# A change to a kernel

A Trainium2 kernel in raw Bass. Each change is traced through the code before it is run; then its result is given, and at the end why.

## The inputs

From the reference program:

~~~python
kernel_name = 'mk_prb_d1_jaxref_r4_178fbd'
_drawn_inputs = setup_inputs
def setup_inputs(seed: int=0):
    np.random.seed(seed)
    _w = jnp.asarray
    def _L0_attn_setup():
        import jax, jax.numpy as jnp
        import numpy as np
        B, T, DM = (4, 512, 256)
        H, DK, DV = (16, 64, 64)
        key = jax.random.key(seed)
        ks = jax.random.split(key, 6)
        s = 0.02
        x = jax.random.normal(ks[0], (B, T, DM), dtype=jnp.float32)
        Wq = jax.random.normal(ks[1], (H, DM, DK), dtype=jnp.float32) * s
        Wk = jax.random.normal(ks[2], (H, DM, DK), dtype=jnp.float32) * s
        Wv = jax.random.normal(ks[3], (H, DM, DV), dtype=jnp.float32) * s
        Wo = jax.random.normal(ks[4], (H * DV, DM), dtype=jnp.float32) * s
        bo = jnp.zeros((DM,), dtype=jnp.float32)
        return {'x': x, 'Wq': Wq, 'Wk': Wk, 'Wv': Wv, 'Wo': Wo, 'bo': bo}
    _L0_attn_in = _L0_attn_setup()
    def _L0_ffn_setup():
        import jax, jax.numpy as jnp
        import numpy as np
        B, S, D = (2, 512, 256)
        I = 128
        E = 16
        TOP_K = 2
        def _mlp(x, wg, wu, wd):
            return jnp.einsum('bsi,id->bsd', jax.nn.silu(x @ wg) * (x @ wu), wd)
        key = jax.random.key(seed)
        ks = jax.random.split(key, 10)
        sc_d = 1.0 / np.sqrt(D)
        sc_i = 1.0 / np.sqrt(I)
        return {'x': jax.random.normal(ks[0], (B, S, D), dtype=jnp.float32), 'gate_w': jax.random.normal(ks[1], (D, E), dtype=jnp.float32) * sc_d, 'gate_b': jnp.zeros((E,), dtype=jnp.float32), 'shared_wg': jax.random.normal(ks[2], (D, I), dtype=jnp.float32) * sc_d, 'shared_wu': jax.random.normal(ks[3], (D, I), dtype=jnp.float32) * sc_d, 'shared_wd': jax.random.normal(ks[4], (I, D), dtype=jnp.float32) * sc_i, 'experts_wg': jax.random.normal(ks[5], (E, D, I), dtype=jnp.float32) * sc_d, 'experts_wu': jax.random.normal(ks[6], (E, D, I), dtype=jnp.float32) * sc_d, 'experts_wd': jax.random.normal(ks[7], (E, I, D), dtype=jnp.float32) * sc_i}
    _L0_ffn_in = _L0_ffn_setup()
    _d = {'L0_attn_x': _L0_attn_in['x'], 'L0_attn_Wq': _L0_attn_in['Wq'], 'L0_attn_Wk': _L0_attn_in['Wk'], 'L0_attn_Wv': _L0_attn_in['Wv'], 'L0_attn_Wo': _L0_attn_in['Wo'], 'L0_attn_bo': _L0_attn_in['bo'], 'L0_ffn_gate_w': _L0_ffn_in['gate_w'], 'L0_ffn_gate_b': _L0_ffn_in['gate_b'], 'L0_ffn_shared_wg': _L0_ffn_in['shared_wg'], 'L0_ffn_shared_wu': _L0_ffn_in['shared_wu'], 'L0_ffn_shared_wd': _L0_ffn_in['shared_wd'], 'L0_ffn_experts_wg': _L0_ffn_in['experts_wg'], 'L0_ffn_experts_wu': _L0_ffn_in['experts_wu'], 'L0_ffn_experts_wd': _L0_ffn_in['experts_wd']}
    _x0 = _d['L0_attn_x']
    _d['L0_attn_x'] = jax.random.normal(jax.random.fold_in(jax.random.key(seed), 1), (16, 512, 256), dtype=_x0.dtype)
    del _x0
    return _d
def setup_inputs(seed=0):
    import zlib
    import numpy as np
    out = dict(_drawn_inputs(seed))
    spreads = {'L0_attn_bo': (0.0, 0.379), 'L0_ffn_gate_b': (0.0, 0.1)}
    factors = {'L0_attn_Wq': 8.0, 'L0_attn_Wk': 8.0, 'L0_attn_Wv': 5.061, 'L0_attn_Wo': 5.084}
    for name, (base, spread) in spreads.items():
        noise = np.random.default_rng([zlib.crc32(name.encode()), seed]).standard_normal(out[name].shape)
        drawn = base * np.exp(spread * noise) if base else spread * noise
        out[name] = jnp.asarray(drawn.astype(out[name].dtype))
    for name, factor in factors.items():
        out[name] = (out[name] * factor).astype(out[name].dtype)
    return out
~~~

## The kernel

This version passes the check below. Parts that the changes do not touch are left out, as marked.

~~~python
from contextlib import ExitStack
import numpy as np
import concourse.bass as bass
from concourse import mybir
F32 = mybir.dt.float32
F32R = mybir.dt.float32r
BF16 = mybir.dt.bfloat16
I32 = mybir.dt.int32
ALU = mybir.AluOpType
ACT = mybir.ActivationFunctionType
AX = mybir.AxisListType
P = 128
B, T, D = 16, 512, 256
H, DK = 16, 64
E, FF = 16, 128
KD = D // P
QT = T // P
NTOK = B * T
TT = NTOK // P
PAIRS = H // 2
HALVES = 2
HI, LO = 0, 1
SCALE = DK ** -0.5
EPS = 1e-5
MASKED = -1e30
SLOT_TILE = 256
SUB = SLOT_TILE // P
SLOT_TILES = 2 * NTOK // SLOT_TILE + E
SLOTS = SLOT_TILES * SLOT_TILE
WPART = KD * FF
WROW = 3 * WPART
PASSES = ((HI, HI), (LO, HI), (HI, LO))
START = 1
DMA = 16
def gate_cols(k):
    return slice(k * FF, (k + 1) * FF)
def up_cols(k):
    return slice(WPART + k * FF, WPART + (k + 1) * FF)
DOWN_COLS = slice(2 * WPART, 3 * WPART)
def wait_apart(eng, semaphore, value, begun):
    value = eng.to_reg(value)
    eng.wait_ge(begun, 1)
    eng.wait_ge(semaphore, value)
def stage_a(nc, ins, dram, keep):
    begun = keep["begun"]
    with ExitStack() as ctx:
        def sb(name, shape, dt=F32):
            return ctx.enter_context(nc.sbuf_tensor("a_" + name, shape, dt))
        def pb(name, shape, dt=F32):
            return ctx.enter_context(nc.psum_tensor("a_" + name, shape, dt))
        def sem(name):
            return ctx.enter_context(nc.semaphore("a_" + name))
# ... lines 53 to 78 left out
        before = sb("before", [P, P], BF16)
# ... lines 80 to 126 left out
        ZERO_PARTS = SLOTS * D // (P * 2048)
# ... lines 128 to 146 left out
        with nc.Block() as block:
# ... lines 148 to 185 left out
            def _(pool):
                for counter in (xn_done, xt_ready, lg_out, lt_out, *xnt_stored, *xn_stored, lo_done):
                    pool.sem_inc(counter, START)
                pool.memset(begun_at[:, :], 0.0).then_inc(begun, 1)
                pool.memset(gate_w[:, :, :], 0.0).then_inc(made, 1)
                pool.memset(zeros[:, :], 0.0).then_inc(zeroed, 1)
                pool.memset(eps[:, :], EPS).then_inc(made, 1)
                pool.memset(ones[:, :], 1.0).then_inc(made, 1)
                pool.memset(ones_b[:, :], 1.0).then_inc(made, 1)
                pool.memset(before[:, :], 1.0).then_inc(made, 1)
                pool.memset(ident[:, :], 0.0).then_inc(made, 1)
                pool.memset(keep["mask"][:, :], 0.0).then_inc(made, 1)
                pool.wait_ge(made, 7)
                pool.affine_select(out=before[:, :], in_=before[:, :], compare_op=ALU.is_gt, fill=0.0, base=0,
                                   pattern=[[1, P]], channel_multiplier=-1).then_inc(made, 1)
                pool.affine_select(out=ident[:, :], in_=ident[:, :], compare_op=ALU.not_equal, fill=1.0, base=0,
                                   pattern=[[-1, P]], channel_multiplier=1).then_inc(made, 1)
                pool.affine_select(out=keep["mask"][:, T - P:T], in_=keep["mask"][:, T - P:T], compare_op=ALU.is_ge,
                                   fill=MASKED, base=0, pattern=[[-1, P]], channel_multiplier=1).then_inc(made, 1)
                pool.iota(rank_i[:, :], pattern=[[-1, E]], base=E, channel_multiplier=0).then_inc(made, 1)
                pool.iota(tile_i[:, :], pattern=[[SLOT_TILE, SLOT_TILES]], base=0, channel_multiplier=0).then_inc(made, 1)
                pool.iota(row_i[:, :], pattern=[[0, 1]], base=0, channel_multiplier=1).then_inc(made, 1)
                for n, (_, view, parts) in enumerate(loads):
                    pool.wait_ge(stage_hi, n + 1)
                    src = view if len(parts[HI].shape) == 3 else view.rearrange("p (j h) d -> p j h d", h=2)
                    pool.tensor_tensor(parts[LO], src, parts[HI].bitcast(F32), ALU.subtract).then_inc(stage_used, 1)
                pool.wait_ge(shared_hi, 1)
                pool.tensor_tensor(shared[:, LO, :], shared_in[:, :], shared[:, HI, :].bitcast(F32), ALU.subtract
                                   ).then_inc(shared_split, 1)
# ... lines 215 to 272 left out
                def normalise(b, loads, r, free):
                    dve.wait_ge(std_done, b + 1)
                    dve.reciprocal(rstd[r][:, :], std[r][:, :]).then_inc(rstd_done, 1)
                    dve.wait_ge(rstd_done, b + 1)
                    dve.wait_ge(xn_stored[r], START + (loads - 1) * DMA)
                    if free is not None:
                        dve.wait_ge(xt_ready, free)
                    for q in range(QT):
                        last = dve.tensor_scalar(xn[r][:, q, :], x_in[r][:, q, :], mean_var[r][:, q, 0:1],
                                                 rstd[r][:, q:q + 1], ALU.subtract, ALU.mult)
                    last.then_inc(xn_done, 1)
# ... lines 284 to 364 left out
            def _(pe):
                pe.wait_ge(made, MADE)
                pe.wait_ge(gw_split, 1)
                with pe.Fori(0, B // 2) as g:
                    for r in range(2):
                        b = g * 2 + r
# ... lines 371 to 393 left out
                for n in range(2):
                    pe.matmul(xt_ps[0][:, n, :], before[:, :], flat[:, n * T:(n + 1) * T], start=True, stop=True)
                    last = pe.matmul(xt_ps[1][:, n, :], ones_b[:, :], flat[:, n * T:(n + 1) * T], start=True, stop=True)
                last.then_inc(rank_ready, 1)
MADE = 13
def stage_b(nc, ins, dram, keep):
    begun = keep["begun"]
    with ExitStack() as ctx:
        def sb(name, shape, dt=F32):
            return ctx.enter_context(nc.sbuf_tensor("b_" + name, shape, dt))
        def pb(name, shape, dt=F32):
            return ctx.enter_context(nc.psum_tensor("b_" + name, shape, dt))
        def sem(name):
            return ctx.enter_context(nc.semaphore("b_" + name))
        DEEP = 4
# ... lines 409 to 435 left out
        SCATTERS = 2 * QT
        def batches(eng, step):
            with eng.Fori(0, B // DEEP - 1) as g:
                for r in range(DEEP):
                    step(g * DEEP + r, g, r, lambda a: True)
            for r in range(DEEP):
                step(B - DEEP + r, B // DEEP - 1, r, lambda a, r=r: r + a < DEEP)
        def round_of(g, r, ahead):
            return g + (r + ahead) // DEEP
        with nc.Block() as block:
            @block.sync
            def _(sp):
# ... lines 448 to 453 left out
                def pack(expert):
                    for n, name in enumerate(("wg", "wu", "wd")):
                        to = dram["experts"][bass.ds(expert, 2), :, n * WPART:(n + 1) * WPART]
                        src = ins["L0_ffn_experts_" + name][bass.ds(expert, 2), :, :]
                        for k in range(KD if n < 2 else 1):
                            part = (to[:, :, k * FF:(k + 1) * FF], src[:, k * P:(k + 1) * P, :]) if n < 2 else (to, src)
                            sp.dma_start(*part).then_inc(packed, DMA)
                def step(b, g, r, there):
# ... lines 462 to 484 left out
            def _(pool):
                for counter in (gu_ready, hidden_done, base_done, y_ready, *base_stored, xt_done):
                    pool.sem_inc(counter, START)
                with pool.Fori(0, B // DEEP) as g:
                    for r in range(DEEP):
                        wait_apart(pool, rows_loaded[r], (g + 1) * DMA, begun)
                        wait_apart(pool, placed, (g * DEEP + r + 1) * 2, begun)
                        for q in range(QT):
                            for n in range(2):
                                pool.indirect_dma_start(
                                    out=dram["queued"][:, :],
                                    out_offset=bass.IndirectOffsetOnAxis(ap=place[r][:, n, q:q + 1], axis=0),
                                    in_=rows[r][:, q, :], in_offset=None,
                                    bounds_check=SLOTS - 1, oob_is_err=False).then_inc(queued[r], DMA)
                for r in range(DEEP):
                    pool.wait_ge(queued[r], B // DEEP * SCATTERS * DMA)
            @block.tensor
            def _(pe):
                def transposes(b, g, r):
                    pe.wait_ge(rows_loaded[r], (g + 1) * DMA)
                    pe.wait_ge(xt_done, START + b * KD)
                    for k in range(KD):
                        for q in range(QT):
                            last = pe.transpose(xt_ps[:, k, q * P:(q + 1) * P], rows[r][:, q, k * P:(k + 1) * P],
                                                ident[:, :])
                        last.then_inc(xt_ready, 1)
                def step(b, g, r, there):
                    pe.wait_ge(xt_done, START + (b + 1) * KD)
                    pe.wait_ge(hidden_done, START + b)
                    for to, cols in ((gate_ps[r % 2], gate_cols), (up_ps[r % 2], up_cols)):
                        n = 0
                        for k in range(KD):
                            for wa, xb in PASSES:
                                n += 1
                                last = pe.matmul(to[:, :], w[:, wa, cols(k)], xt[r % 2][:, xb, k, :], start=(n == 1),
                                                 stop=(n == KD * len(PASSES)))
                    last.then_inc(gu_ready, 1)
                    if there(1):
                        transposes(b + 1, round_of(g, r, 1), (r + 1) % DEEP)
                    pe.wait_ge(hs_done, b + 1)
                    pe.wait_ge(base_done, START + b)
                    for q in range(QT):
                        for n, (ha, wb) in enumerate(PASSES):
                            last = pe.matmul(y_ps[:, q, :], hs[r % 2][:, ha, q * P:(q + 1) * P], w[:, wb, DOWN_COLS],
                                             start=(n == 0), stop=(n == len(PASSES) - 1))
                    last.then_inc(y_ready, 1)
                transposes(0, 0, 0)
                batches(pe, step)
            @block.scalar
            def _(act):
                def split_xt(b, r):
                    for k in range(KD):
                        act.wait_ge(xt_ready, b * KD + k + 1)
                        act.activation(xt[r % 2][:, HI, k, :], xt_ps[:, k, :], ACT.Copy).then_inc(xt_hi, 1)
                def step(b, g, r, there):
                    act.wait_ge(gu_ready, START + b + 1)
                    act.activation(tanh[:, :], gate_ps[r % 2][:, :], ACT.Tanh, scale=0.5).then_inc(tanh_done, 1)
                    if there(1):
                        split_xt(b + 1, r + 1)
                    act.wait_ge(hidden_done, START + b + 1)
                    act.wait_ge(y_ready, START + b)
                    act.activation(hs[r % 2][:, HI, :], hidden[r % 2][:, :], ACT.Copy).then_inc(hs_hi, 1)
                split_xt(0, 0)
                batches(act, step)
            @block.vector
            def _(dve):
                def look_up(b, g, r):
                    dve.wait_ge(rows_loaded[r], (g + 1) * DMA)
                    for n in range(2):
                        dve.tensor_copy(place[r][:, n, :], keep["slot"][n][:, bass.ds(b * QT, QT)]).then_inc(placed, 1)
# ... lines 555 to 559 left out
                def step(b, g, r, there):
                    if there(2):
                        look_up(b + 2, round_of(g, r, 2), (r + 2) % DEEP)
                    dve.wait_ge(tanh_done, b + 1)
                    dve.scalar_tensor_tensor(gated[:, :], tanh[:, :], 1.0, gate_ps[r % 2][:, :], ALU.add, ALU.mult
# ... lines 565 to 584 left out
                dve.wait_ge(bo_loaded, DMA)
                look_up(0, 0, 0)
                look_up(1, 0, 1)
                split_xt(0, 0)
                batches(dve, step)
def stage_c(nc, dram, keep):
    begun = keep["begun"]
    with ExitStack() as ctx:
        def sb(name, shape, dt=F32):
            return ctx.enter_context(nc.sbuf_tensor("c_" + name, shape, dt))
        def pb(name, shape, dt=F32):
            return ctx.enter_context(nc.psum_tensor("c_" + name, shape, dt))
        def sem(name):
            return ctx.enter_context(nc.semaphore("c_" + name))
        DEEP = 4
        FETCH = 6
# ... lines 601 to 623 left out
        ROUNDS = SLOT_TILES // DEEP
        def ticks(eng, before, tick):
            for t in range(-before, 0):
                tick(t, -1, t % DEEP, lambda a, t=t: t + a >= 0)
            with eng.Fori(0, ROUNDS - 2) as g:
                for r in range(DEEP):
                    tick(g * DEEP + r, g, r, lambda a: True)
            for t in range(SLOT_TILES - 2 * DEEP, SLOT_TILES):
                tick(t, t // DEEP, t % DEEP, lambda a, t=t: t + a < SLOT_TILES)
        def round_of(g, r, ahead):
            return g + (r + ahead) // DEEP
        with nc.Block() as block:
            @block.sync
            def _(sp):
                def load(t, r):
                    sp.dma_start(x[r][:, :, :], dram["queued"][bass.ds(t * SLOT_TILE, SLOT_TILE), :]
                                 .rearrange("(s p) d -> p s d", p=P)).then_inc(x_loaded[r], DMA)
                def tick(t, g, r, there):
                    if there(FETCH):
                        wait_apart(sp, xt_ready, START + t + FETCH - DEEP + 1, begun)
                        load(t + FETCH, (r + FETCH) % DEEP)
                    wait_apart(sp, y_done, START + t + 1, begun)
                    sp.dma_start(dram["routed"][bass.ds(t * SLOT_TILE, SLOT_TILE), :]
                                 .rearrange("(s p) d -> p s d", p=P), y[r][:, :, :]).then_inc(y_stored[r], DMA)
                for t in range(FETCH):
                    if t >= DEEP:
                        sp.wait_ge(xt_ready, START + t - DEEP + 1)
                    load(t, t % DEEP)
                ticks(sp, 0, tick)
                for r in range(DEEP):
                    sp.wait_ge(y_stored[r], START + ROUNDS * DMA)
            @block.gpsimd
            def _(pool):
                for counter in (xt_ready, gu_ready, y_ready, xt_done, hidden_done, y_done, down_split, *y_stored, w_split):
                    pool.sem_inc(counter, START)
                def gather(t, r):
                    wait_apart(pool, row_done, t + 1, begun)
                    pool.indirect_dma_start(
                        out=w_in[r][:, :], out_offset=None, in_=dram["experts"].rearrange("e p n -> (e p) n"),
                        in_offset=bass.IndirectOffsetOnAxis(ap=row[r][:, 0:1], axis=0),
                        bounds_check=E * P - 1, oob_is_err=False).then_inc(w_loaded[r], DMA)
                def split(t, r):
                    wait_apart(pool, w_hi, t + 1, begun)
                    cols = slice(0, 2 * WPART)
                    pool.tensor_tensor(w[r][:, LO, cols], w_in[r][:, cols], w[r][:, HI, cols].bitcast(F32), ALU.subtract
                                       ).then_inc(w_split, 1)
                def tick(t, g, r, there):
                    if there(3):
                        split(t + 3, (r + 3) % DEEP)
                    if there(FETCH):
                        wait_apart(pool, w_split, START + t + 3, begun)
                        wait_apart(pool, down_split, START + t + 3, begun)
                        gather(t + FETCH, (r + FETCH) % DEEP)
                for r in range(DEEP):
                    gather(r, r)
                for r in range(3):
                    split(r, r)
                    if r + DEEP < FETCH:
                        wait_apart(pool, w_split, START + r + 1, begun)
                        wait_apart(pool, down_split, START + r + 1, begun)
                        gather(r + DEEP, r)
                ticks(pool, 0, tick)
            @block.tensor
# ... lines 687 to 756 left out
            def _(dve):
                def look_up(t, r):
                    dve.tensor_copy(row[r][:, :], keep["weight_row"][:, bass.ds(t, 1)]).then_inc(row_done, 1)
                def tick(t, g, r, there):
                    if there(0) and there(FETCH):
                        dve.wait_ge(w_loaded[(r + 2) % DEEP], (round_of(g, r, 2) + 1) * DMA)
                        look_up(t + FETCH, (r + FETCH) % DEEP)
                    if there(2):
                        dve.wait_ge(xt_hi, t + 3)
# ... lines 766 to 785 left out
                for t in range(FETCH):
                    if t >= DEEP:
                        dve.wait_ge(w_loaded[t % DEEP], DMA)
                    look_up(t, t % DEEP)
                for t in range(3):
                    split_down(t, t)
                ticks(dve, 2, tick)
def stage_d(nc, dram, keep, out):
    begun = keep["begun"]
    with ExitStack() as ctx:
        def sb(name, shape, dt=F32):
            return ctx.enter_context(nc.sbuf_tensor("d_" + name, shape, dt))
        def sem(name):
            return ctx.enter_context(nc.semaphore("d_" + name))
# ... lines 800 to 819 left out
        def bank(name):
            return ctx.enter_context(nc.psum_tensor("d_" + name, [P, T], F32))
# ... lines 822 to 836 left out
        norm_done = sem("norm_done")
        t_ready = [sem(f"t_ready{h}") for h in range(2)]
        t_out = [sem(f"t_out{h}") for h in range(2)]
        o_ready, o_hi, o_out = sem("o_ready"), sem("o_hi"), sem("o_out")
        placed, gathered, shared_out = sem("placed"), sem("gathered"), sem("shared_out")
        weighted, first_added, routed_added = sem("weighted"), sem("first_added"), sem("routed_added")
        out_d = out.rearrange("b (q p) d -> b p q d", p=P)
        vp_loaded = [sem(f"vp_loaded{r}") for r in range(2)]
        k_copied = [sem(f"k_copied{r}") for r in range(2)]
        V_GROUPS = 2 * QT
        T_FIRST = V_GROUPS // 2
        M = 2
        OUT_VIA = (M, 1, 0, M)
        T_USES = [QT * PAIRS + V_GROUPS // 2 + OUT_VIA.count(h) for h in range(2)]
        PROJ = 2 * PAIRS
        M_USES = PROJ + QT // 2
        M_OUTS = 2 * PROJ + QT // 2
        M_FIRST = 4
        GATHERS = 2 * QT
        K_COLS = [max(2 * P, (i + 1) * P) for i in range(QT)]
        def unit(b, jp, r):
            return b * PAIRS + jp * 2 + r
        def head_half(h):
            return slice(h * DK, (h + 1) * DK)
        with nc.Block() as block:
            @block.sync
            def _(sp):
                def load_weights(which, pair):
                    sp.dma_start(w_pair[which][:, :, :, :].rearrange("p s k n -> p (s k n)").bitcast(F32),
                                 keep["wqk"][:, bass.ds(pair, 1), which, :, :, :].rearrange("p j s k n -> p (j s k n)").bitcast(F32)
                                 ).then_inc(w_loaded[which], DMA)
                def load_xnt(batch):
                    for k in range(KD):
                        sp.dma_start(xnt[:, :, k, :].bitcast(F32), dram["xnt"][bass.ds(batch, 1)].rearrange(
                            "b p (a k t) -> (b p) a k t", a=HALVES, k=KD)[:, :, k, :]).then_inc(xnt_loaded[k], DMA)
                def load_v_pair(pair, r):
                    sp.dma_start(vp[:, r, :, :], v[:, :, bass.ds(pair * P, P)]).then_inc(vp_loaded[r], DMA)
                def copy_keys(r):
                    for h in range(2):
# ... lines 876 to 886 left out
                sp.wait_ge(m_ready, 3)
                load_weights(1, 2)
                sp.wait_ge(m_ready, 4)
                load_weights(0, 2)
                sp.wait_ge(m_hi, 6)
                copy_keys(1)
                for h in range(2):
                    sp.wait_ge(t_out[h], T_FIRST)
                load_v_pair(0, 0)
                with sp.Fori(0, B) as b:
                    def load_v(un, r):
                        wait_apart(sp, o_ready, START + b * PAIRS + un, begun)
                        load_v_pair(un + 1, 1 - r)
                    def load_keys(un, pair):
                        wait_apart(sp, m_ready, M_FIRST + b * M_USES + un * 2 + 1, begun)
                        load_weights(1, pair)
                    def copy_split_keys(un, r):
                        wait_apart(sp, m_hi, 2 * M_FIRST + (b * PAIRS + un) * 4 + 2, begun)
                        copy_keys(r)
                    def load_queries(un, pair):
                        wait_apart(sp, m_ready, M_FIRST + b * M_USES + un * 2 + 2, begun)
                        load_weights(0, pair)
                    wait_apart(sp, m_out, b * M_OUTS + 2 * M_FIRST, begun)
                    wait_apart(sp, t_out[1], b * T_USES[1] + T_FIRST, begun)
                    sp.dma_start(base[:, :, :], dram["base"][bass.ds(b, 1)].rearrange("b p q d -> (b p) q d")
                                 ).then_inc(base_loaded, DMA)
                    with sp.Fori(0, PAIRS // 2 - 2) as jp:
                        for r in range(2):
                            un = jp * 2 + r
# ... lines 916 to 925 left out
                    copy_split_keys(PAIRS - 3, 1)
                    wait_apart(sp, m_ready, M_FIRST + b * M_USES + (PAIRS - 3) * 2 + 2, begun)
                    load_xnt((b + 1) & (B - 1))
                    load_weights(0, 0)
                    load_v(PAIRS - 2, 0)
                    load_keys(PAIRS - 2, 1)
                    copy_split_keys(PAIRS - 2, 0)
                    load_queries(PAIRS - 2, 1)
                    load_keys(PAIRS - 1, 2)
                    copy_split_keys(PAIRS - 1, 1)
                    load_queries(PAIRS - 1, 2)
                    for h in range(2):
                        wait_apart(sp, t_out[h], b * T_USES[h] + QT * PAIRS + 2 * T_FIRST, begun)
                    load_v_pair(0, 0)
                    wait_apart(sp, t_out[1], (b + 1) * T_USES[1] + T_FIRST, begun)
                    wait_apart(sp, m_out, (b + 1) * M_OUTS + 2 * M_FIRST, begun)
                    sp.dma_start(out_d[bass.ds(b, 1)].rearrange("b p q d -> (b p) q d"), summed[:, :, :]
                                 ).then_inc(stored, DMA)
                sp.wait_ge(stored, START + B * DMA)
                sp.wait_ge(vp_loaded[0], (B * PAIRS // 2 + 1) * DMA)
                sp.wait_ge(vp_loaded[1], B * PAIRS // 2 * DMA)
                for r in range(2):
                    sp.wait_ge(k_copied[r], (B * PAIRS // 2 + 1) * 2 * DMA)
                sp.wait_ge(w_loaded[0], (B * PAIRS + 3) * DMA)
                sp.wait_ge(w_loaded[1], (B * PAIRS + 3) * DMA)
            @block.tensor
            def _(pe):
                def project(which, loaded, before, xnts=None):
                    pe.wait_ge(w_loaded[which], loaded)
                    if before is not None:
                        pe.wait_ge(m_hi, before[0])
                        pe.wait_ge(m_out, before[1])
                    n = 0
                    for k in range(KD):
                        if xnts is not None:
                            pe.wait_ge(xnt_loaded[k], xnts * DMA)
                        for wa, xb in PASSES:
# ... lines 963 to 966 left out
                def scores(r, i, outs, before):
                    if outs is not None:
                        pe.wait_ge(m_out, outs[0])
                        pe.wait_ge(k_copied[r], outs[1])
                    for h in range(2):
                        if before is not None:
                            pe.wait_ge(s_out, before * 2 + h + 1)
                        cols = K_COLS[i]
                        for hl in range(HALVES):
                            last = pe.matmul(s_ps[i % 2][h][:, 0:cols], qs[r][h][:, i * P:(i + 1) * P],
                                             ks[r][h][hl][:, 0:cols], start=(hl == 0), stop=(hl == 1))
                        last.then_inc(s_ready, 1)
                def transposes(i, step_no, uses):
                    for h in range(2):
                        pe.wait_ge(norm_done, step_no * 2 + h + 1)
                        pe.wait_ge(t_out[h], uses[h])
                        for j in range(i + 1):
                            last = pe.transpose(t_ps[h][:, j * P:(j + 1) * P], probs[i][h][:, j * P:(j + 1) * P], ident[:, :])
                        last.then_inc(t_ready[h], 1)
                def weigh(r, i, u, uses, copied):
                    if i == 0:
                        pe.wait_ge(o_out, START + u)
                        pe.wait_ge(vp_loaded[r], copied)
                    for h in range(2):
                        pe.wait_ge(t_out[h], uses[h] + 1)
                    for j in range(i + 1):
                        for h in range(2):
                            last = pe.matmul(o_ps[head_half(h), i * P:(i + 1) * P], vp[:, r, j, head_half(h)],
                                             probs_t[h][i % 2][:, j, :], start=(j == 0), stop=(j == i))
                    if i == QT - 1:
                        last.then_inc(o_ready, 1)
                def project_v(first_uses):
                    for g in range(V_GROUPS):
                        tok, half = divmod(g, 2)
                        if first_uses is not None:
                            pe.wait_ge(t_out[half], first_uses[half] + tok)
                        elif tok:
                            pe.wait_ge(t_out[half], tok)
                        n = 0
                        for k in range(KD):
                            for xa, wb in PASSES:
                                n += 1
                                last = pe.matmul(t_ps[half][:, :], xnt[:, xa, k, tok * P:(tok + 1) * P],
                                                 wv[:, wb, k, half * T:(half + 1) * T], start=(n == 1),
                                                 stop=(n == KD * len(PASSES)))
                        last.then_inc(t_ready[half], 1)
                def project_out(b, t_uses, outs):
                    for q, via in enumerate(OUT_VIA):
                        if via == M:
                            to, ready = m_ps, m_ready
                            pe.wait_ge(m_out, outs + OUT_VIA[:q].count(M))
                        else:
                            to, ready = t_ps[via], t_ready[via]
                            pe.wait_ge(t_out[via], t_uses[via])
                        for j in range(PAIRS):
                            if j == PAIRS - 1 and q == 0:
                                pe.wait_ge(o_out, START + (b + 1) * PAIRS)
                            elif j == 0 and q == 0:
                                pe.wait_ge(o_out, START + (b + 1) * PAIRS - 1)
                            for n, (oa, wb) in enumerate(PASSES):
                                last = pe.matmul(to[:, 0:D], out_t[oa][:, j, q * P:(q + 1) * P], wo[:, wb, j, :],
                                                 start=(j == 0 and n == 0),
                                                 stop=(j == PAIRS - 1 and n == len(PASSES) - 1))
                        last.then_inc(ready, 1)
                for k in range(KD):
                    pe.wait_ge(xnt_loaded[k], DMA)
                project_v(None)
                project(1, DMA, None)
                project(0, DMA, (2, 2))
                pe.wait_ge(cleared, 2)
                project(1, 2 * DMA, (4, 4))
                project(0, 2 * DMA, (6, 6))
                scores(0, 0, (4, 2 * DMA), None)
                scores(0, 1, None, None)
                scores(0, 2, None, 0)
                with pe.Fori(0, B) as b:
                    with pe.Fori(0, PAIRS // 2) as jp:
                        for r in range(2):
                            un = jp * 2 + r
                            u = unit(b, jp, r)
                            his = 2 * M_FIRST + b * 2 * PROJ + un * 4
                            outs = 2 * M_FIRST + b * M_OUTS + un * 4
                            def uses(i):
                                return [T_FIRST + b * T_USES[h] + un * QT + i for h in range(2)]
                            for i in range(QT):
                                transposes(i, u * QT + i, uses(i))
                                if i == 0:
                                    scores(r, QT - 1, None, u * QT + 1)
                                else:
                                    scores(1 - r, i - 1, (outs, (b * (PAIRS // 2) + jp + 1 + r) * 2 * DMA) if i == 1 else None,
                                           u * QT + i + 1)
                                if i == 0:
                                    project(1, (u + 3) * DMA, (his, outs), b + 1 + ((un + 2) >> 3))
                                if i:
                                    weigh(r, i - 1, u, uses(i - 1), (b * (PAIRS // 2) + jp + 1) * DMA)
                                if i == 2:
                                    project(0, (u + 3) * DMA, (his + 2, outs + 2))
                            weigh(r, QT - 1, u, uses(QT - 1), None)
                    v_uses = [T_FIRST + b * T_USES[h] + QT * PAIRS for h in range(2)]
                    project_v(v_uses)
                    project_out(b, [uses + T_FIRST for uses in v_uses], 2 * M_FIRST + b * M_OUTS + 2 * PROJ)
            @block.scalar
            def _(act):
                def split_keys(r, ready):
                    act.wait_ge(m_ready, ready)
                    for h in range(2):
                        act.activation(ks[r][h][HI][head_half(h), :], m_ps[head_half(h), :], ACT.Copy).then_inc(m_hi, 1)
                def split_queries(r, ready):
                    act.wait_ge(m_ready, ready)
                    for h in range(2):
                        act.activation(qs[r][h][head_half(h), :], m_ps[head_half(h), :], ACT.Copy).then_inc(m_hi, 1)
                def exponentials(i, step_no):
                    act.wait_ge(bias_done, step_no + 1)
                    for h in range(2):
                        part = probs[i][h][:, 0:(i + 1) * P]
                        act.activation(part, part, ACT.Exp, bias=bias[i][:, h:h + 1], scale=SCALE,
                                       accum_out=total[i][:, h:h + 1]).then_inc(exp_done, 1)
                def take_v(copied, ready):
                    for r in range(2) if copied is not None else ():
                        act.wait_ge(vp_loaded[r], copied)
                    for tok in range(QT):
                        act.wait_ge(t_ready[0], ready + tok + 1)
                        act.activation(v[:, tok, 0:T], t_ps[0][:, :], ACT.Copy).then_inc(t_out[0], 1)
                take_v(None, 0)
                split_keys(0, 1)
                split_queries(0, 2)
                split_keys(1, 3)
                split_queries(1, 4)
                for i in range(2):
                    exponentials(i, i)
                with act.Fori(0, B) as b:
                    with act.Fori(0, PAIRS // 2) as jp:
                        for r in range(2):
                            u = unit(b, jp, r)
                            for i in range(QT):
                                act.wait_ge(t_ready[0], T_FIRST + b * T_USES[0] + (jp * 2 + r) * QT + i + 1)
                                act.activation(probs_t[0][i % 2][:, 0:i + 1, :], t_ps[0][:, 0:(i + 1) * P].rearrange(
                                    "p (j n) -> p j n", n=P), ACT.Copy).then_inc(t_out[0], 1)
                                ready = M_FIRST + b * M_USES + (jp * 2 + r) * 2
                                if i == 1:
                                    split_keys(r, ready + 1)
                                if i == 3:
                                    split_queries(r, ready + 2)
                                exponentials((i + 2) % QT, u * QT + i + 2)
                            act.wait_ge(o_ready, START + u + 1)
                            act.activation(out_t[HI][:, bass.ds(jp * 2 + r, 1), :].rearrange("p a t -> p (a t)"),
                                           o_ps[:, :], ACT.Copy).then_inc(o_hi, 1)
                    take_v((b + 1) * (PAIRS // 2) * DMA, T_FIRST + b * T_USES[0] + QT * PAIRS)
            @block.vector
            def _(dve):
                def split_keys(r, his):
                    for h in range(2):
                        dve.wait_ge(m_hi, his + h + 1)
                        dve.tensor_tensor(ks[r][h][LO][head_half(h), :], m_ps[head_half(h), :],
                                          ks[r][h][HI][head_half(h), :].bitcast(F32), ALU.subtract).then_inc(m_out, 1)
                def split_queries(r, his):
                    for h in range(2):
                        dve.wait_ge(m_hi, his + h + 1)
                        dve.tensor_tensor(qs[r][h][head_half(1 - h), :], m_ps[head_half(h), :],
                                          qs[r][h][head_half(h), :].bitcast(F32), ALU.subtract).then_inc(m_out, 1)
# ... lines 1127 to 1137 left out
                def invert(i, step_no):
                    dve.wait_ge(exp_done, step_no * 2 + 2)
                    dve.reciprocal(inverse[i][:, :], total[i][:, :]).then_inc(inverse_done, 1)
                def take_v(copied, ready):
                    for r in range(2) if copied is not None else ():
                        dve.wait_ge(vp_loaded[r], copied)
                    for tok in range(QT):
                        dve.wait_ge(t_ready[1], ready + tok + 1)
                        dve.tensor_copy(v[:, tok, T:2 * T], t_ps[1][:, :]).then_inc(t_out[1], 1)
                def look_up(batch):
                    for n in range(2):
                        dve.tensor_copy(place[:, n, :], keep["slot"][n][:, bass.ds(batch * QT, QT)]).then_inc(placed, 1)
                look_up(0)
                take_v(None, 0)
                split_keys(0, 0)
                split_queries(0, 2)
                split_keys(1, 4)
                split_queries(1, 6)
                for i in range(3):
                    maxima(i, i)
                for i in range(2):
                    invert(i, i)
                with dve.Fori(0, B) as b:
                    with dve.Fori(0, PAIRS // 2) as jp:
                        for r in range(2):
                            u = unit(b, jp, r)
                            for i in range(QT):
                                dve.wait_ge(t_ready[1], T_FIRST + b * T_USES[1] + (jp * 2 + r) * QT + i + 1)
                                dve.tensor_copy(probs_t[1][i % 2][:, 0:i + 1, :], t_ps[1][:, 0:(i + 1) * P].rearrange(
                                    "p (j n) -> p j n", n=P)).then_inc(t_out[1], 1)
                                if i == 1:
                                    split_keys(r, 2 * M_FIRST + u * 4)
                                if i == 3:
                                    split_queries(r, 2 * M_FIRST + u * 4 + 2)
                                if i in (0,):
                                    maxima((i + 3) % QT, u * QT + i + 3,
                                           lambda: invert((i + 2) % QT, u * QT + i + 2))
                                else:
                                    maxima((i + 3) % QT, u * QT + i + 3)
                                    invert((i + 2) % QT, u * QT + i + 2)
                            dve.wait_ge(o_hi, u + 1)
                            dve.tensor_tensor(out_t[LO][:, bass.ds(jp * 2 + r, 1), :].rearrange("p a t -> p (a t)"),
                                              o_ps[:, :], out_t[HI][:, bass.ds(jp * 2 + r, 1), :].rearrange(
                                                  "p a t -> p (a t)").bitcast(F32), ALU.subtract).then_inc(o_out, 1)
                    dve.wait_ge(routed_added, START + b)
                    for n in range(2):
                        dve.tensor_copy(share[:, n, :], keep["weight"][n][:, bass.ds(b * QT, QT)]).then_inc(shared_out, 1)
                    dve.wait_ge(gathered, (b + 1) * GATHERS * DMA)
                    look_up((b + 1) & (B - 1))
                    take_v((b + 1) * (PAIRS // 2) * DMA, T_FIRST + b * T_USES[1] + QT * PAIRS)
                    dve.wait_ge(routed_added, START + b + 1)
                    dve.wait_ge(stored, START + b * DMA)
                    for q, via in enumerate(OUT_VIA):
                        if via == M:
                            dve.wait_ge(m_ready, M_FIRST + (b + 1) * M_USES - OUT_VIA[q + 1:].count(M))
                        else:
                            dve.wait_ge(t_ready[via], T_FIRST + (b + 1) * T_USES[via])
                        dve.tensor_tensor(summed[:, q, :], (m_ps if via == M else t_ps[via])[:, 0:D], base[:, q, :],
                                          ALU.add).then_inc(m_out if via == M else t_out[via], 1)
            @block.gpsimd
            def _(pool):
                for counter in (o_out, o_ready, stored, routed_added):
                    pool.sem_inc(counter, START)
                def gather(nth):
                    wait_apart(pool, placed, (nth + 1) * 2, begun)
                    for q in range(QT):
                        for n in range(2):
                            pool.indirect_dma_start(
                                out=routed[:, n, q, :], out_offset=None, in_=dram["routed"][:, :],
                                in_offset=bass.IndirectOffsetOnAxis(ap=place[:, n, q:q + 1], axis=0),
                                bounds_check=SLOTS - 1, oob_is_err=False).then_inc(gathered, DMA)
                gather(0)
                def normalise(i, step_no):
                    wait_apart(pool, inverse_done, step_no + 1, begun)
                    for h in range(2):
                        part = probs[i][h][:, 0:(i + 1) * P]
                        pool.tensor_scalar(part, part, inverse[i][:, h:h + 1], 1.0, ALU.mult, ALU.mult).then_inc(norm_done, 1)
                for r in range(2):
                    for h in range(2):
                        last = pool.memset(ks[r][h][LO][head_half(1 - h), :].bitcast(F32), 0.0)
                    last.then_inc(cleared, 1)
                normalise(0, 0)
                with pool.Fori(0, B) as b:
                    with pool.Fori(0, PAIRS // 2) as jp:
                        for r in range(2):
                            for i in range(QT):
                                normalise((i + 1) % QT, unit(b, jp, r) * QT + i + 1)
                    wait_apart(pool, shared_out, (b + 1) * 2, begun)
                    wait_apart(pool, base_loaded, (b + 1) * DMA, begun)
                    wait_apart(pool, gathered, (b + 1) * GATHERS * DMA, begun)
                    for n in range(2):
                        for q in range(QT):
                            last = pool.tensor_scalar(routed[:, n, q, :], routed[:, n, q, :], share[:, n, q:q + 1], 1.0,
                                                      ALU.mult, ALU.mult)
                        last.then_inc(weighted, 1)
                    wait_apart(pool, weighted, (b + 1) * 2, begun)
                    pool.tensor_tensor(base[:, :, :], base[:, :, :], routed[:, 0, :, :], ALU.add).then_inc(first_added, 1)
                    wait_apart(pool, first_added, b + 1, begun)
                    pool.tensor_tensor(base[:, :, :], base[:, :, :], routed[:, 1, :, :], ALU.add).then_inc(routed_added, 1)
                    wait_apart(pool, routed_added, START + b + 1, begun)
                    gather(b + 1)
                pool.wait_ge(gathered, (B + 1) * GATHERS * DMA)
def program(nc, ins, out):
    with ExitStack() as ctx:
        def sb(name, shape, dt=F32):
            return ctx.enter_context(nc.sbuf_tensor(name, shape, dt))
        dram = {
            "xn": nc.dram_tensor("xn_rows", [B, P, QT, D], F32).ap(),
            "xnt": nc.dram_tensor("xnt_split", [B, P, HALVES * KD * T], F32).ap(),
            "base": nc.dram_tensor("base_rows", [B, P, QT, D], F32).ap(),
            "experts": nc.dram_tensor("expert_rows", [E, P, WROW], F32).ap(),
            "queued": nc.dram_tensor("queued_rows", [SLOTS, D], F32).ap(),
            "routed": nc.dram_tensor("routed_rows", [SLOTS, D], F32).ap(),
        }
        keep = {
            "begun": ctx.enter_context(nc.semaphore("begun")),
# ... lines 1254 to 1267 left out
NAMES = ["L0_attn_x", "L0_attn_Wq", "L0_attn_Wk", "L0_attn_Wv", "L0_attn_Wo", "L0_attn_bo", "L0_ffn_gate_w",
         "L0_ffn_gate_b", "L0_ffn_shared_wg", "L0_ffn_shared_wu", "L0_ffn_shared_wd", "L0_ffn_experts_wg",
         "L0_ffn_experts_wu", "L0_ffn_experts_wd"]
def kernel(**inputs):
    import concourse.bacc as bacc
    from concourse.bass_utils import run_bass_kernel_spmd
    nc = bacc.Bacc("TRN2", target_bir_lowering=False, num_devices=1)
    arrays, ins = {}, {}
    for name in NAMES:
        a = np.ascontiguousarray(inputs[name])
        arrays[f"in_{name}"] = a
        ins[name] = nc.dram_tensor(f"in_{name}", a.shape, mybir.dt.from_np(a.dtype), kind="ExternalInput").ap()
    out = nc.dram_tensor("out_0", (B, T, D), F32, kind="ExternalOutput").ap()
    program(nc, ins, out)
    result = run_bass_kernel_spmd(nc, [arrays], core_ids=[0])
    return result.results[0]["out_0"]
~~~

## The check

Each version is built for the chip and then run in the instruction-level simulator with its race detector on. The run must end, and the outputs must be finite and agree with the reference within bounds. A version can fail by a data race, a semaphore race, a deadlock, NaN or inf, wrong values, a read of memory that it has not written, or a refusal by the build. The simulator fills memory that was never written with NaN and refuses most reads of bytes that still belong to an earlier tile. The race detector takes semaphore waits and drains, with what follows from them, as order. Queue order serves between TensorE's matmuls and transposes, except in the row-tile case below; on another engine it does not order a compute instruction's write after an earlier compute instruction's read, whatever the distance. It also counts as data races, when nothing orders them, two engines on one PSUM bank and 32-partition quadrant, reads included; two matmuls from different row tiles of one tiling mode into one bank and quadrant; and two Pool instructions in which different Q7 cores both read or both write the same 16 partitions, the cores being counted from each operand's start partition. A wait on an engine's compute instruction covers its earlier compute instructions. Most reads of SBUF or PSUM bytes last written under another tensor's name are refused, padding included.

## Change 1, to the kernel above

~~~diff
--- before.py
+++ after.py
@@ -858,6 +858,8 @@
             return b * PAIRS + jp * 2 + r
         def head_half(h):
             return slice(h * DK, (h + 1) * DK)
+        def v_uses_of(last):
+            return 0 if last else T_FIRST
         with nc.Block() as block:
             @block.sync
             def _(sp):
@@ -893,7 +895,7 @@
                 for h in range(2):
                     sp.wait_ge(t_out[h], T_FIRST)
                 load_v_pair(0, 0)
-                with sp.Fori(0, B) as b:
+                def batch(b, last):
                     def load_v(un, r):
                         wait_apart(sp, o_ready, START + b * PAIRS + un, begun)
                         load_v_pair(un + 1, 1 - r)
@@ -934,15 +936,19 @@
                     load_keys(PAIRS - 1, 2)
                     copy_split_keys(PAIRS - 1, 1)
                     load_queries(PAIRS - 1, 2)
-                    for h in range(2):
-                        wait_apart(sp, t_out[h], b * T_USES[h] + QT * PAIRS + 2 * T_FIRST, begun)
-                    load_v_pair(0, 0)
-                    wait_apart(sp, t_out[1], (b + 1) * T_USES[1] + T_FIRST, begun)
+                    if not last:
+                        for h in range(2):
+                            wait_apart(sp, t_out[h], b * T_USES[h] + QT * PAIRS + 2 * T_FIRST, begun)
+                        load_v_pair(0, 0)
+                    wait_apart(sp, t_out[1], (b + 1) * T_USES[1] + v_uses_of(last), begun)
                     wait_apart(sp, m_out, (b + 1) * M_OUTS + 2 * M_FIRST, begun)
                     sp.dma_start(out_d[bass.ds(b, 1)].rearrange("b p q d -> (b p) q d"), summed[:, :, :]
                                  ).then_inc(stored, DMA)
+                with sp.Fori(0, B - 1) as b:
+                    batch(b, False)
+                batch(B - 1, True)
                 sp.wait_ge(stored, START + B * DMA)
-                sp.wait_ge(vp_loaded[0], (B * PAIRS // 2 + 1) * DMA)
+                sp.wait_ge(vp_loaded[0], B * PAIRS // 2 * DMA)
                 sp.wait_ge(vp_loaded[1], B * PAIRS // 2 * DMA)
                 for r in range(2):
                     sp.wait_ge(k_copied[r], (B * PAIRS // 2 + 1) * 2 * DMA)
@@ -1039,7 +1045,7 @@
                 scores(0, 0, (4, 2 * DMA), None)
                 scores(0, 1, None, None)
                 scores(0, 2, None, 0)
-                with pe.Fori(0, B) as b:
+                def batch(b, last):
                     with pe.Fori(0, PAIRS // 2) as jp:
                         for r in range(2):
                             un = jp * 2 + r
@@ -1063,8 +1069,12 @@
                                     project(0, (u + 3) * DMA, (his + 2, outs + 2))
                             weigh(r, QT - 1, u, uses(QT - 1), None)
                     v_uses = [T_FIRST + b * T_USES[h] + QT * PAIRS for h in range(2)]
-                    project_v(v_uses)
-                    project_out(b, [uses + T_FIRST for uses in v_uses], 2 * M_FIRST + b * M_OUTS + 2 * PROJ)
+                    if not last:
+                        project_v(v_uses)
+                    project_out(b, [uses + v_uses_of(last) for uses in v_uses], 2 * M_FIRST + b * M_OUTS + 2 * PROJ)
+                with pe.Fori(0, B - 1) as b:
+                    batch(b, False)
+                batch(B - 1, True)
             @block.scalar
             def _(act):
                 def split_keys(r, ready):
@@ -1094,7 +1104,7 @@
                 split_queries(1, 4)
                 for i in range(2):
                     exponentials(i, i)
-                with act.Fori(0, B) as b:
+                def batch(b, last):
                     with act.Fori(0, PAIRS // 2) as jp:
                         for r in range(2):
                             u = unit(b, jp, r)
@@ -1111,7 +1121,11 @@
                             act.wait_ge(o_ready, START + u + 1)
                             act.activation(out_t[HI][:, bass.ds(jp * 2 + r, 1), :].rearrange("p a t -> p (a t)"),
                                            o_ps[:, :], ACT.Copy).then_inc(o_hi, 1)
-                    take_v((b + 1) * (PAIRS // 2) * DMA, T_FIRST + b * T_USES[0] + QT * PAIRS)
+                    if not last:
+                        take_v((b + 1) * (PAIRS // 2) * DMA, T_FIRST + b * T_USES[0] + QT * PAIRS)
+                with act.Fori(0, B - 1) as b:
+                    batch(b, False)
+                batch(B - 1, True)
             @block.vector
             def _(dve):
                 def split_keys(r, his):
@@ -1157,7 +1171,7 @@
                     maxima(i, i)
                 for i in range(2):
                     invert(i, i)
-                with dve.Fori(0, B) as b:
+                def batch(b, last):
                     with dve.Fori(0, PAIRS // 2) as jp:
                         for r in range(2):
                             u = unit(b, jp, r)
@@ -1182,18 +1196,22 @@
                     dve.wait_ge(routed_added, START + b)
                     for n in range(2):
                         dve.tensor_copy(share[:, n, :], keep["weight"][n][:, bass.ds(b * QT, QT)]).then_inc(shared_out, 1)
-                    dve.wait_ge(gathered, (b + 1) * GATHERS * DMA)
-                    look_up((b + 1) & (B - 1))
-                    take_v((b + 1) * (PAIRS // 2) * DMA, T_FIRST + b * T_USES[1] + QT * PAIRS)
+                    if not last:
+                        dve.wait_ge(gathered, (b + 1) * GATHERS * DMA)
+                        look_up(b + 1)
+                        take_v((b + 1) * (PAIRS // 2) * DMA, T_FIRST + b * T_USES[1] + QT * PAIRS)
                     dve.wait_ge(routed_added, START + b + 1)
                     dve.wait_ge(stored, START + b * DMA)
                     for q, via in enumerate(OUT_VIA):
                         if via == M:
                             dve.wait_ge(m_ready, M_FIRST + (b + 1) * M_USES - OUT_VIA[q + 1:].count(M))
                         else:
-                            dve.wait_ge(t_ready[via], T_FIRST + (b + 1) * T_USES[via])
+                            dve.wait_ge(t_ready[via], (b + 1) * T_USES[via] + v_uses_of(last))
                         dve.tensor_tensor(summed[:, q, :], (m_ps if via == M else t_ps[via])[:, 0:D], base[:, q, :],
                                           ALU.add).then_inc(m_out if via == M else t_out[via], 1)
+                with dve.Fori(0, B - 1) as b:
+                    batch(b, False)
+                batch(B - 1, True)
             @block.gpsimd
             def _(pool):
                 for counter in (o_out, o_ready, stored, routed_added):
@@ -1217,7 +1235,7 @@
                         last = pool.memset(ks[r][h][LO][head_half(1 - h), :].bitcast(F32), 0.0)
                     last.then_inc(cleared, 1)
                 normalise(0, 0)
-                with pool.Fori(0, B) as b:
+                def batch(b, last):
                     with pool.Fori(0, PAIRS // 2) as jp:
                         for r in range(2):
                             for i in range(QT):
@@ -1234,9 +1252,13 @@
                     pool.tensor_tensor(base[:, :, :], base[:, :, :], routed[:, 0, :, :], ALU.add).then_inc(first_added, 1)
                     wait_apart(pool, first_added, b + 1, begun)
                     pool.tensor_tensor(base[:, :, :], base[:, :, :], routed[:, 1, :, :], ALU.add).then_inc(routed_added, 1)
-                    wait_apart(pool, routed_added, START + b + 1, begun)
-                    gather(b + 1)
-                pool.wait_ge(gathered, (B + 1) * GATHERS * DMA)
+                    if not last:
+                        wait_apart(pool, routed_added, START + b + 1, begun)
+                        gather(b + 1)
+                with pool.Fori(0, B - 1) as b:
+                    batch(b, False)
+                batch(B - 1, True)
+                pool.wait_ge(gathered, B * GATHERS * DMA)
 def program(nc, ins, out):
     with ExitStack() as ctx:
         def sb(name, shape, dt=F32):
~~~

### Trace

1. The hunks in order, all in stage_d.
 - New helper `v_uses_of(last)`: 0 or T_FIRST.
 - sync: `Fori(0, B)` becomes `batch(b, last)`, run by `Fori(0, B - 1)` and once with b = 15. The last trip drops the waits on `t_out[h]` and `load_v_pair(0, 0)`; its store wait on `t_out[1]` and the closing `vp_loaded[0]` wait change.
 - tensor: same split; `project_v` dropped from the last trip, `project_out` counts changed.
 - scalar: `take_v` dropped from the last trip.
 - vector: the `gathered` wait, `look_up` and `take_v` dropped from the last trip; `t_ready[via]` target changed.
 - gpsimd: the `routed_added` wait and `gather(b + 1)` dropped from the last trip; the final `gathered` target changed.

2. Constants. QT = 4, PAIRS = 8, V_GROUPS = 8, T_FIRST = 4, OUT_VIA = (2, 1, 0, 2). T_USES[h] = 32 + 4 + 1 = 37 for each h. PROJ = 16, M_USES = 18, M_OUTS = 34, M_FIRST = 4, GATHERS = 8.

3. Do the `t_ready` and `t_out` counts still agree? Before the loop `project_v(None)` gives each half 4 increments. A non-last batch gives 32 transposes, 4 from project_v and 1 from project_out, which is 37. At the start of b = 15 each stands at 4 + 555 = 559. The last batch adds 32 to reach 591, then one projection to 592.

4. Tensor, last batch. `v_uses` = 4 + 15·37 + 32 = 591. `project_out` uses 591 + 0, so `t_out[via]` >= 591 means all 32 copies of that bank are out. In b = 0 it is 4 + 32 + 4 = 40, after take_v. Both match the producers: ACT for half 0, DVE for half 1.

5. Vector, last batch. It waits `t_ready[via]` >= 16·37 + 0 = 592, exactly the value after project_out. For b = 0 the target is 37 + 4 = 41: 4 + 37, unchanged. The increments of `t_out[1]` for via 1 and `t_out[0]` for via 0 take each to 592.

6. Sync store, last batch: `t_out[1]` >= 592 and `m_out` >= 16·34 + 8 = 552. m_out begins with 8 from the four initial splits (2 each), and each batch adds 8 units × 4 + 2 = 34, so 552 is reached at the second M sum. That sum is q = 3, last in DVE order. Does the wait cover q = 2, which increments `t_out[0]`? The m_out wait is on a later DVE instruction, and a wait on an engine's compute instruction covers its earlier compute instructions. It closes.

7. m_ready: PE's last batch still projects keys and queries for two units ahead. `load_xnt((b + 1) & (B - 1))`, with b = 15 as a plain integer, gives 0, and `xnt_loaded` for un 6 and 7 is awaited at b + 1 + 1 = 17 loads. The sync code still issues 16 in batches plus the initial one, on printed evidence. Thus 17 remains reachable. DVE's m_ready waits for the last trip are 4 + 288 − 1 = 291 and 292; PE has 4 + 16·18 = 292 in total. They agree.

8. Is the first read of xnt by project_v dropped harmful to xnt ordering? `load_xnt` in the last trip waits for `m_ready` 4 + 270 + 10 + 2 = 286, covering the query projection of unit 5, the last in-batch reader of xnt before units 6 and 7 project with the new one. The earlier batch's project_v is earlier on PE and is covered too. After the reload, nothing but units 6 and 7 reads xnt in the last trip. That closes.

9. v loads. Pair 0 goes into slot 0. Initially 1 load; each batch has `load_v` for un 0..6, whose writes go to slot 1 − r: un even fills slot 1 (4 loads), un odd fills slot 0 (3 loads), plus `load_v_pair(0, 0)` at the end. The last trip gives 4 and 3. The totals for slot 0 are 1 + 15·4 + 3 = 64; for slot 1, 64. The new final waits are 16·8/2·DMA = 64·DMA for both. In the last trip weigh at jp = 3 asks copied = (15·4 + 3 + 1)·DMA = 64·DMA on either slot; both are met. take_v at b = 14 asks for 60·DMA on both slots: slot 0 holds 1 + 56 + 3 = 60 before the next load, and slot 1 holds 60. The load waits `t_out` at b·37 + 40, which take_v produces. No cycle.

10. The `vp_loaded` values as a semaphore race: slot 0's next load follows t_out from take_v, which itself waited on the previous count, so loads of one slot stay one in flight. Unchanged order.

11. Removed waits on the last trip. take_v's ACT and DVE waits on vp_loaded guarded the write of `v` against reads by DMA; with no write the guard is moot. After ACT's last `o_hi`, nothing follows on ACT. ACT's exponentials in the last unit run ahead, as do DVE's maxima and invert and Pool's normalise; PE's scores run for unit 0 of batch 16 as before, with `k_copied` (b·4 + jp + 1 + r)·2·DMA at b = 15, jp = 3, r = 1: 65·2·DMA, matching the final wait of 65·2. Unchanged.

12. project_out after the last weigh, without project_v between. It reads `out_t`: q = 0 goes to m_ps, waiting `m_out` 8 + 510 + 32 = 550, i.e. all keys and queries splits, then `o_out` 1 + 127 before j = 0 and 1 + 128 before j = 7. The latter increments after DVE's LO write, which waited `o_hi` from ACT's HI write. No dependence on project_v. It writes t_ps[1] under 591: DVE's 32nd copy is done. Is t_ps read elsewhere by another engine? ACT alone reads t_ps[0], until project_out's result, which DVE reads after `t_ready[0]` 592. ACT's last read precedes PE's write through `t_out[0]` 591. Bank order closes.

13. `t_out[0]` has two producers, ACT and DVE. In batch b + 1 ACT's first increment waits t_ready[0] from PE transposes waiting t_out[0] >= 4 + (b+1)·37, which includes DVE's sum. Unchanged; in the last trip DVE's increment is final and ordered behind PE's 591 wait.

14. Gathers. Pool does gather(0) before, then gather(1..15) in batches 0..14: 16 gathers, 16·8·DMA, the new final value. Batch 15 waits `gathered` 16·8·DMA, met by gather(15). `placed` for gather(15) needs 32: look_up(0) plus look_up(1..15) gives 32. look_up(b + 1) for b ≤ 14 stays below 16, so the mask is not needed. Its overwrite of `place` still waits `gathered`.

15. DVE's removed `gathered` wait on the last trip: the share copies wait `routed_added` START + 15, and the sum reads base after `routed_added` START + 16. Pool increments that after second add, with no dependence on look_up. shared_out stays 32. `stored` START + 15·DMA guards summed. All closed. Pool's final wait is on an already reached value.

16. Builder matters. `b` is an int in the last trip: `bass.ds(15, 1)`, `bass.ds(60, 4)`, and in jp loops the register expression mixes with ints as it did with b. `b + 1 + ((un + 2) >> 3)` keeps `un` a loop value. `to_reg` receives ints such as b + 1; passing code calls `wait_apart(pool, placed, ...)` with gather(0), which is an int, so that form is accepted. Plain wait_ge with int is used before loops. `m_out` and others in `wait_apart` outside the loop are likewise int. `dram["base"][bass.ds(15, 1)]` with static int: `bass.ds` on an int occurs in `load_v_pair(0, 0)`, and `load_weights(1, 2)`. Each is printed as a passing use.

17. Python scoping: sync's `batch` closes over `b` through the nested helpers, and `v_uses_of` is defined before the block. `uses` in the list comprehension is local and leaves the def in the loop alone. Sync lines in the jp loop are partly omitted, but in the last trip are only reached by b as int.

18. Code size doubles for these loop bodies and more registers may be live; nothing printed gives a limit, and the nested depth is the same. The fresh loops of jp run after the outer loop closes.

19. Every changed target meets its producer total, and each dropped wait goes with the access it guarded. The riskiest access is project_out's write to `t_ps` directly after the transposes; it is closed by `pe.wait_ge(t_out[via], t_uses[via])` at 591. A pass is forecast, with leftover doubt in omitted sync lines and in static expressions for the builder.

Verdict before the run: it passes the check (chance of passing: 88 in 100).

### Result

The version deadlocked.

~~~text
DeadlockException: Deadlock detected!
simulate(): machine quiescent with 26 timeline(s) still parked — deadlock:
  core 0 I-3287: parked on SemWait { wait: SyncWait { sync_type: semaphore, id: 206, ant_name: Some("d_t_out0"), wait_mode: sem_ge_reg, wait_value: None, wait_reg: Some("SP_tmp_3282") }, receive_overhead_ns: 0 }
  core 0 I-4082: parked on SemWait { wait: SyncWait { sync_type: semaphore, id: 207, ant_name: Some("d_t_out1"), wait_mode: sem_ge_reg, wait_value: None, wait_reg: Some("PE_tmp_4072") }, receive_overhead_ns: 29 }
  core 0 I-4950: parked on SemWait { wait: SyncWait { sync_type: semaphore, id: 204, ant_name: Some("d_t_ready0"), wait_mode: sem_ge_reg, wait_value: None, wait_reg: Some("Activation_tmp_4947") }, receive_overhead_ns: 8 }
  core 0 I-5932: parked on SemWait { wait: SyncWait { sync_type: semaphore, id: 212, ant_name: Some("d_gathered"), wait_mode: sem_ge_reg, wait_value: None, wait_reg: Some("Pool_tmp_5928") }, receive_overhead_ns: 35 }
[cut]
~~~

## Trying a fix

Pool is parked on `d_gathered` with a register target, so it waits inside a batch for rows that were never requested. In Pool's `batch(b, last)`, the weighting loop runs `last = pool.tensor_scalar(...)`, which overwrites the new parameter. The instruction object is truthy, so `if not last:` drops `gather(b + 1)` from every trip, contrary to step 14. `gather(0)` supplies 128; b = 1 needs 256. DVE then stops at its own `gathered` wait and never reaches `take_v`. Thus `project_v` stalls on `t_out[1]`, ACT on `t_ready[0]` and SP on `t_out[0]`, as the message lists. The repair must keep the flag intact until its test; renaming the local result does that. No other printed `batch` body assigns `last`; the helpers that do have their own scope.

~~~diff
--- before.py
+++ after.py
@@ -1246,7 +1246,7 @@
                     for n in range(2):
                         for q in range(QT):
-                            last = pool.tensor_scalar(routed[:, n, q, :], routed[:, n, q, :], share[:, n, q:q + 1], 1.0,
+                            scaled = pool.tensor_scalar(routed[:, n, q, :], routed[:, n, q, :], share[:, n, q:q + 1], 1.0,
                                                       ALU.mult, ALU.mult)
-                        last.then_inc(weighted, 1)
+                        scaled.then_inc(weighted, 1)
                     wait_apart(pool, weighted, (b + 1) * 2, begun)
                     pool.tensor_tensor(base[:, :, :], base[:, :, :], routed[:, 0, :, :], ALU.add).then_inc(first_added, 1)
~~~

With the flag intact, batches 0 to 14 issue `gather(1)` to `gather(15)`, and `gathered` reaches 16·8·16 = 2048, the total that batch 15 and Pool's final wait require. `take_v` then runs, which frees PE, ACT and SP. The rename adds no instruction or wait. What remains is a second fault hidden in the last trip, which the deadlock kept from running: its counts of 591, 592 and 552 hold on a recount, so the risk is small. Chance of passing: 92 in 100.

The patched version passed the check.

The run confirms the cause and that the last-trip counts hold together; the patched version was not run on a chip. The patch cures the fault: the gathers return, no order is added beyond what the change meant to keep, and no part of the change is given up. One forecast clause is false: "The rename adds no instruction or wait". Against the failing version, batches 0 to 14 regain the `routed_added` wait, the `placed` wait inside `gather` and eight indirect DMAs each. The printed code shows no further place to mend.

## Why change 1 failed

The rule is Python's: an assignment inside a function rebinds a parameter of that name, and a later test reads the new value. Before the change nothing in stage_d's Pool block tested `last`, and `gather(b + 1)` stood unconditionally in Pool's loop. A chip would hang too (not run): the program lacks the gathers, and the Trainium skill's hang page names unsatisfiable semaphore waits as a cause of hangs.

The trace in hindsight. Step 14 went wrong: "Pool does gather(0) before, then gather(1..15) in batches 0..14". It assumed that `if not last:` tested the argument passed to `batch`. The line that rebinds it, `last = pool.tensor_scalar(...)`, was printed. Step 1's gpsimd line has the same slip: as written, the wait and the gather are dropped from every trip, not only the last.

Step 17 raised scoping but looked only at sync's closures, `v_uses_of` and `uses`; it did not search each `batch` body for an assignment to its own parameter.

Step 15's reliance on Pool reaching `routed_added`, its "Pool's final wait is on an already reached value" and step 19's "Every changed target meets its producer total" fall with it. The counts in steps 3 to 6 and 9 hold once the gathers exist, as in the patched version.

To carry over. When a loop body becomes a function with a new flag parameter, search that body for assignments to the same name before the flag is tested, on every engine, before counting the semaphore increments that the flag guards.
